# A change to a kernel

A Trainium2 kernel in raw Bass. Each change is traced through the code before it is run; then its result is given, and at the end why.

## The inputs

From the reference program:

~~~python
kernel_name = 'mk_decoder_postln_d2_seqx_r8_89e35b'
~~~

The reference program's inputs, by name, type and shape:

~~~text
x: float32 [32, 128, 128]
ctx_1024: float32 [32, 128, 128]
mask_BxS2_ff1: float32 [32, 128]
L0_attn_Wq: float32 [128, 128]
L0_attn_Wk: float32 [8, 128]
L0_attn_Wv: float32 [8, 128]
L0_xattn_Wq: float32 [128, 128]
L0_xattn_Wk: float32 [128, 128]
L0_xattn_Wv: float32 [128, 128]
L0_xattn_Wo: float32 [128, 128]
L0_ffn_wqkv: float32 [2, 128, 1536]
L0_ffn_q_scale: float32 [2, 64]
L0_ffn_k_scale: float32 [2, 64]
L0_ffn_wo: float32 [2, 512, 128]
L0_ffn_ln_g: float32 [2, 128]
L0_ffn_ln_b: float32 [2, 128]
L0_ffn_w1: float32 [2, 128, 682]
L0_ffn_b1: float32 [2, 682]
L0_ffn_w2: float32 [2, 341, 128]
L0_ffn_b2: float32 [2, 128]
L1_attn_W_kv_down: float32 [128, 128]
L1_attn_W_k_up: float32 [128, 128]
L1_attn_W_v_up: float32 [128, 128]
L1_attn_W_q: float32 [128, 128]
L1_attn_W_q_rope: float32 [128, 32]
L1_attn_W_k_rope: float32 [128, 32]
L1_attn_W_o: float32 [128, 128]
L1_xattn_wq: float32 [128, 128]
L1_xattn_wk: float32 [128, 128]
L1_xattn_wv: float32 [128, 128]
L1_xattn_ln_gamma: float32 [128]
L1_xattn_ln_beta: float32 [128]
L1_xattn_dense_w: float32 [128, 128]
L1_xattn_dense_b: float32 [128]
L1_ffn_in_proj_w: float32 [4, 384, 128]
L1_ffn_in_proj_b: float32 [4, 384]
L1_ffn_out_proj_w: float32 [4, 128, 128]
L1_ffn_out_proj_b: float32 [4, 128]
L1_ffn_ln1_w: float32 [4, 128]
L1_ffn_ln1_b: float32 [4, 128]
L1_ffn_lin1_w: float32 [4, 512, 128]
L1_ffn_lin1_b: float32 [4, 512]
L1_ffn_lin2_w: float32 [4, 128, 512]
L1_ffn_lin2_b: float32 [4, 128]
L1_ffn_ln2_w: float32 [4, 128]
L1_ffn_ln2_b: float32 [4, 128]
L1_ffn_gate_w: float32 [4, 128]
L1_ffn_gate_b: float32 [4]
~~~

## The kernel

This version passes the check below. Parts that the changes do not touch are left out, as marked.

~~~python
import numpy as np
import concourse.bass as bass
from concourse import mybir
F32 = mybir.dt.float32
F32R = mybir.dt.float32r
U32 = mybir.dt.uint32
BF16 = mybir.dt.bfloat16
ACT = mybir.ActivationFunctionType
ALU = mybir.AluOpType
AXX = mybir.AxisListType.X
B, S, D = 32, 128, 128
G = 4
NG = B // G
H, HD = 16, 8
HU = 4
NU = H // HU
LH, LD, WINDOW = 8, 64, 64
# ... lines 18 to 30 left out
def bcast(ap, dim, n):
    a = ap.unsqueeze(dim)
    shape = list(a.shape)
    shape[dim] = n
    return a.broadcast_to(shape)
# ... lines 36 to 38 left out
        self.sem = nc.alloc_semaphore(name)
# ... lines 40 to 42 left out
class Signals:
# ... lines 44 to 72 left out
        self.scaled = self.new(nc, "scaled")
# ... lines 74 to 82 left out
        self.ebias = self.new(nc, "ebias")
# ... lines 84 to 90 left out
        self.xs_ready = self.new(nc, "xs_ready")
        self.ht_ready = self.new(nc, "ht_ready")
        self.q_sq = self.new(nc, "q_sq")
        self.k_sq = self.new(nc, "k_sq")
        self.q_rot = self.new(nc, "q_rot")
        self.k_rot = self.new(nc, "k_rot")
        self.q_ss = self.new(nc, "q_ss")
        self.k_ss = self.new(nc, "k_ss")
        self.q_norm = self.new(nc, "q_norm")
        self.k_norm = self.new(nc, "k_norm")
        self.q_turned = self.new(nc, "q_turned")
        self.k_turned = self.new(nc, "k_turned")
        self.floored = self.new(nc, "floored")
        self.powered = self.new(nc, "powered")
        self.parts_added = self.new(nc, "parts_added")
        self.biased = self.new(nc, "biased")
        self.x_shifted = self.new(nc, "x_shifted")
# ... lines 108 to 116 left out
        self.scored = self.new(nc, "scored")
        self.maxed = self.new(nc, "maxed")
        self.shifted = self.new(nc, "shifted")
        self.exped = self.new(nc, "exped")
        self.turned = self.new(nc, "turned")
        self.pt_ready = self.new(nc, "pt_ready")
        self.mixed = self.new(nc, "mixed")
        self.inverted = self.new(nc, "inverted")
        self.divided = self.new(nc, "divided")
        self.added = self.new(nc, "added")
        self.on_turned = self.new(nc, "on_turned")
        self.ot_ready = self.new(nc, "ot_ready")
        self.projected = self.new(nc, "projected")
        self.xn_ready = self.new(nc, "xn_ready")
        self.x_turned = self.new(nc, "x_turned")
# ... lines 132 to 135 left out
        self.k_done = self.new(nc, "k_done")
        self.v_done = self.new(nc, "v_done")
        self.q_ready = self.new(nc, "q_ready")
        self.k_ready = self.new(nc, "k_ready")
        self.v_ready = self.new(nc, "v_ready")
        self.stats = self.new(nc, "stats")
        self.means = self.new(nc, "means")
        self.spread = self.new(nc, "spread")
        self.vars = self.new(nc, "vars")
        self.rstd = self.new(nc, "rstd")
        self.nmean = self.new(nc, "nmean")
# ... lines 147 to 159 left out
        self.second.stats, self.second.means, self.second.spread = self.stats2, self.means2, self.spread2
        self.second.vars, self.second.rstd, self.second.nmean = self.vars2, self.rstd2, self.nmean2
# ... lines 162 to 169 left out
    def close(self, **counts):
        for signal in self.all:
            signal.base += counts.get(signal.name, 0)
# ... lines 173 to 197 left out
def pipeline(eng, n, depth, step, first=0):
    head = (depth - 1) + (depth - 1) % 2
    for k in range(first, head):
        step(k, k % 2, [0 <= k - d < n for d in range(depth)])
    with eng.Fori(head // 2, n // 2) as i:
        for p in range(2):
            step(i * 2 + p, p, [True] * depth)
    for k in range(n, n + depth - 1):
        step(k, k % 2, [0 <= k - d < n for d in range(depth)])
# ... lines 207 to 230 left out
def dyn(start, size):
    return slice(start, start + size) if isinstance(start, int) else bass.ds(start, size)
# ... lines 233 to 263 left out
class Projection:
# ... lines 265 to 303 left out
                pe.transpose(m.ps[4][:, 0:S], self.bv, m.c("ident")).then_inc(s.bv_turned.sem, 1)
# ... lines 305 to 362 left out
    def close(self):
        s = self.s
        s.close(q_done=NG, k_done=NG, v_done=NG, q_ready=NG, k_ready=NG, v_ready=NG)
        if self.bv is not None:
            s.close(bv_turned=1, bv_ready=1, ob_made=1, ob_ready=1)
        if self.turn:
            s.close(x_turned=NG, xt_ready=NG)
        if self.ln:
            s.close(stats=NG, means=NG, spread=NG, vars=NG, rstd=NG, nmean=NG, xn_ready=NG)
        if self.ctx is not None:
            for q in range(2):
                s.ct_loaded[q].base += 16 * (NG // 2)
# ... lines 375 to 378 left out
class Attention:
    def __init__(self, m, s, front, *, causal, scale, w_out, target, loaded=None, previous=None, following=None):
        self.m, self.s, self.front, self.causal, self.scale, self.w_out, self.target = m, s, front, causal, scale, w_out, target
        self.loaded, self.previous, self.following = loaded, previous, following
# ... lines 383 to 453 left out
    def tensor(self, pe):
# ... lines 455 to 459 left out
        def scores(t):
# ... lines 461 to 466 left out
            for r in range(NU):
                for j in range(HU):
                    rows = slice(32 * j, 32 * j + 32)
                    last = pe.matmul(m.ps[j][:, r * S:(r + 1) * S], m.Qd[rows, t.slot, r, t.half],
                                     m.Kd[rows, t.slot, r, t.half], start=not causal, stop=True,
                                     skip_group_check=True)
# ... lines 473 to 495 left out
                pe.transpose(m.ps[6][:, S:2 * S], m.ON[:, t.par, :], m.c("ident")).then_inc(s.on_turned.sem, 1)
# ... lines 497 to 501 left out
                pe.transpose(m.ps[6][:, 0:S], m.M[:, t.par, :], m.c("ident")).then_inc(s.m_turned.sem, 1)
# ... lines 503 to 537 left out
    def scalar(self, act):
        m, s, front, scale, w_out = self.m, self.s, self.front, self.scale, self.w_out
        def exp(t, u):
            act.wait_ge(*s.logits(2 * t.b + u + 1))
            act.wait_ge(*s.mixed(t.b - 1 + u))
            act.activation(m.PTS[:, (2 * t.at + u) % 3], m.banks[:, 4:6, :], ACT.Exp, scale=scale).then_inc(s.exped.sem, 1)
# ... lines 544 to 626 left out
    def close(self):
        m, s, w_out = self.m, self.s, self.w_out
        self.front.close()
        s.close(hi_ready=NC, lo_ready=2 * NC, v_staged=B, scored=B, maxed=2 * B, m_split=B, m_rest=B, m_turned=B, blocked=HU * B,
                m_ready=B, logits=2 * B, exped=2 * B, mixed=B, oe_ready=B, o_turned=B, inverted=B, divided=B, added=B)
        for slot in range(RING // 2):
            s.stacked[slot].base += CHUNK * len(range(slot, NC, RING // 2))
        for par in range(2):
            s.m_stacked[par].base += 16 * (B // 2)
        if w_out is not None:
            s.close(on_turned=B, ot_ready=B, projected=B)
def wide_attention(nc, m, s, *, causal, scale, wide, w_out, target):
# ... lines 639 to 644 left out
    with nc.Block() as block:
# ... lines 646 to 681 left out
        def _(pe):
            def mix(b, q, r):
                pe.wait_ge(*s.pt_ready(b * NU + r + 1))
                if r == 0:
                    pe.wait_ge(*s.v_staged(b + 1))
                    pe.wait_ge(*s.oe_ready(b))
                for j in range(HU):
                    last = pe.matmul(m.ps[6][32 * j:32 * j + 32, r * S:(r + 1) * S], m.VSW[:, q, r * HU + j, :],
                                     m.PT[:, r % 2, j * S:(j + 1) * S], start=True, stop=True,
                                     skip_group_check=True)
                last.then_inc(s.mixed.sem, 1)
# ... lines 693 to 715 left out
                        pe.transpose(m.ps[7][:, 0:S], m.ON[:, q, :], m.c("ident")).then_inc(s.on_turned.sem, 1)
# ... lines 717 to 733 left out
        def _(act):
            def evacuate(b, r):
                act.wait_ge(*s.turned(b * NU + r + 1))
                act.wait_ge(*s.mixed(b * NU + r - 1))
                act.activation(m.PT[:, r % 2, :], m.ps[4 + r % 2][:, :], ACT.Copy).then_inc(s.pt_ready.sem, 1)
            def exp(b, r):
                act.wait_ge(*s.shifted(b * NU + r + 1))
                act.activation(m.PR[:, r, :], m.PR[:, r, :], ACT.Exp, scale=scale).then_inc(s.exped.sem, 1)
# ... lines 742 to 763 left out
        def _(dve):
# ... lines 765 to 789 left out
            def divide(b, p):
                dve.wait_ge(*s.inverted(b + 1))
                if w_out is not None:
                    dve.wait_ge(*s.on_turned(b - 1))
                dve.tensor_tensor(m.ON[:, p, :].rearrange("p (h d) -> p h d", h=H), o[:, :, 0:HD],
                                  bcast(m.rs[:, :], 2, HD), ALU.mult).then_inc(s.divided.sem, 1)
            def add(b, p):
                x = m.X[:, dyn(b, 1), :].rearrange("p a d -> p (a d)")
                if w_out is not None:
                    dve.wait_ge(*s.projected(b + 1))
                    src = m.ps[7][:, 0:D]
                else:
                    dve.wait_ge(*s.divided(b + 1))
                    src = m.ON[:, p, :]
                dst = x if target == "x" else m.QT[:, dyn(b * S, S)]
                dve.tensor_tensor(dst, src, x, ALU.add).then_inc(s.added.sem, 1)
# ... lines 806 to 827 left out
    s.close(hi_ready=B, lo_ready=B, staged=B, v_staged=B, scored=NU * B, maxed=NU * B, shifted=NU * B, exped=NU * B, turned=NU * B,
            pt_ready=NU * B, mixed=NU * B, oe_ready=B, o_turned=B, inverted=B, divided=B, added=B)
    if w_out is not None:
        s.close(on_turned=B, ot_ready=B, projected=B)
def ln_stats(dve, m, s, g, p, n, src, eps, halves=False):
    for j in range(n):
        last = dve.bn_stats(m.st[:, p, j, :], src(j))
    last.then_inc(s.stats.sem, 1)
    dve.wait_ge(*s.stats(g + 1))
# ... lines 837 to 839 left out
    dve.scalar_tensor_tensor(m.cv[:, p, 0:n], st[:, :, 2], eps * D, st[:, :, 5], ALU.add,
                             ALU.add).then_inc(s.means.sem, 1)
    dve.wait_ge(*s.means(g + 1))
    if halves:
        dve.tensor_tensor(m.sm[:, p, 0:n], m.sm[:, p, 0:n], m.c("minus_half")[:, 0:n], ALU.mult)
    dve.scalar_tensor_tensor(m.dd[:, p, 0:n], m.df[:, p, 0:n], 0.25, m.df[:, p, 0:n], ALU.mult,
                             ALU.mult).then_inc(s.spread.sem, 1)
    dve.wait_ge(*s.spread(g + 1))
    dve.scalar_tensor_tensor(m.ve[:, p, 0:n], m.cv[:, p, 0:n], 1.0 / D, m.dd[:, p, 0:n], ALU.mult,
                             ALU.add).then_inc(s.vars.sem, 1)
def ln_apply(dve, m, s, g, p, n, src, dst):
    dve.wait_ge(*s.rstd(g + 1))
    dve.scalar_tensor_tensor(m.nm[:, p, 0:n], m.sm[:, p, 0:n], -0.5, m.rv[:, p, 0:n], ALU.mult,
                             ALU.mult).then_inc(s.nmean.sem, 1)
    dve.wait_ge(*s.nmean(g + 1))
    for j in range(n):
        last = dve.tensor_scalar(dst(j), src(j), m.rv[:, p, j:j + 1], m.nm[:, p, j:j + 1], ALU.mult, ALU.add)
    return last
def ln_halves(dve, m, s, g, p, n, src, eps):
    dve.wait_ge(*s.nmean(g - 1))
    ln_stats(dve, m, s, g, p, n, src, eps, halves=True)
def ln_scales(pool, m, s, g, p, n):
    rstd_on(pool, m, s, g, p, n)
    pool.wait_ge(*s.rstd(g + 1))
    pool.tensor_tensor(m.nm[:, p, 0:n], m.sm[:, p, 0:n], m.rv[:, p, 0:n], ALU.mult).then_inc(s.nmean.sem, 1)
def ln_finish(act, m, s, g, p, n, src, dst):
    act.wait_ge(*s.nmean(g + 1))
    for j in range(n):
        last = act.activation(dst(j), src(j), ACT.Identity, bias=m.nm[:, p, j:j + 1], scale=m.rv[:, p, j:j + 1])
    return last
def rstd_on(pool, m, s, g, p, n):
    pool.wait_ge(*s.vars(g + 1))
    pool.tensor_tensor(m.rv[:, p, 0:n], m.ve[:, p, 0:n], m.c("minus_half")[:, 0:n], ALU.pow).then_inc(s.rstd.sem, 1)
def local_presets(nc, m, s):
    fields, half = m.local, LD // 2
    with nc.Block() as block:
# ... lines 876 to 879 left out
        def _(dve):
            dve.wait_ge(m.rest_loaded, 16)
            for d in range(DEPTH):
                for i, (co, si, sc, factor) in enumerate((("qcos", "qsin", "qs", 8.0), ("kcos", "ksin", "ks", 1.0))):
                    sc = m.w(f"f{d}_{sc}")
                    dve.scalar_tensor_tensor(fields.straight[:, d, i, :], m.c(co), factor, sc, ALU.mult, ALU.mult)
                    dve.scalar_tensor_tensor(fields.swapped[:, d, i, 0:half], m.c(si)[:, 0:half], factor,
                                             sc[:, half:LD], ALU.mult, ALU.mult)
                    dve.scalar_tensor_tensor(fields.swapped[:, d, i, half:LD], m.c(si)[:, half:LD], factor,
                                             sc[:, 0:half], ALU.mult, ALU.mult)
        @block.gpsimd
# ... lines 891 to 897 stand in the diff
        self.m, self.s, self.d, self.previous, self.following = m, s, d, previous, None
    def sync(self, sp):
        pass
    def hand_over(self, program, eng):
        bases = self.s.mark()
        self.close()
        program(eng)
        self.s.back_to(bases)
# ... lines 906 to 939 stand in the diff
        def project_to(bank, at, q, done):
            pe.matmul(m.ps[bank][:, :], fields.HT[:, q, :], wqkv[:, at * LH * LD:(at + 1) * LH * LD],
# ... lines 942 to 962 stand in the diff
                for i in range(4):
# ... lines 964 to 1016 stand in the diff
                              start=True, stop=False, skip_group_check=True)
                for i in range(W):
                    for w in range(2):
                        rows = slice(64 * w, 64 * w + 64)
                        last = pe.matmul(m.ps[4 + w][:, i * S:(i + 1) * S], fields.QT[rows, i, :],
# ... lines 1022 to 1033 stand in the diff
                    last = pe.matmul(m.ps[3][:, 0:D], fields.OT[:, i * S:(i + 1) * S], wo[:, i * D:(i + 1) * D],
                                     start=i == 0, stop=i == 3)
                last.then_inc(s.projected.sem, 1)
            if isinstance(k, int) and k == B + 1:
                self.hand_over(self.following.first_shift, pe)
            if isinstance(k, int) and k == B + 3:
                self.hand_over(self.following.first_turn, pe)
        pipeline(pe, B, 5, step)
    def scalar(self, act):
        m, s, fields = self.m, self.s, self.m.local
        def squares(i, a, done, summed, squared):
# ... lines 1045 to 1083 stand in the diff
                act.wait_ge(*s.v_done(k - 1))
# ... lines 1085 to 1101 stand in the diff
    def vector(self, dve):
        m, s, fields = self.m, self.s, self.m.local
        half, straight, swapped = LD // 2, fields.straight[:, self.d], fields.swapped[:, self.d]
        def rotate(i, a, squared, used, rotated):
            dve.wait_ge(*squared(a + 1))
            dve.wait_ge(*used(a))
            src = m.ps[i][:, :].rearrange("p (h d) -> p h d", h=LH)
            dve.tensor_tensor(fields.T1[:, i].rearrange("p (h d) -> p h d", h=LH), src,
                              bcast(straight[:, i, :], 1, LH), ALU.mult)
            t2 = fields.T2[:, i].rearrange("p (h d) -> p h d", h=LH)
            dve.tensor_tensor(t2[:, :, 0:half], src[:, :, half:LD],
                              bcast(swapped[:, i, 0:half], 1, LH), ALU.mult)
            dve.tensor_tensor(t2[:, :, half:LD], src[:, :, 0:half],
                              bcast(swapped[:, i, half:LD], 1, LH), ALU.mult).then_inc(rotated.sem, 1)
# ... lines 1116 to 1143 stand in the diff
                dve.tensor_tensor(x, m.ps[3][:, 0:D], x, ALU.add).then_inc(s.added.sem, 1)
            if on[1]:
# ... lines 1146 to 1163 stand in the diff
                self.hand_over(self.following.first_norm, dve)
        pipeline(dve, B, 6, step)
    def close(self):
# ... lines 1167 to 1175 stand in the diff
        self.m, self.s, self.d = m, s, d
    def sync(self, sp):
        pass
    def shift(self, pe, k, p):
        m, s, f = self.m, self.s, self.m.mlp
        pe.wait_ge(*s.xs_ready(k + 1))
        pe.wait_ge(*s.xt_ready(k))
        pe.matmul(m.ps[0][:, 0:G * 64], m.c("shift"), f.XS[:, p, :, 64:D], start=True,
                  stop=True).then_inc(s.x_shifted.sem, 1)
    def turn(self, pe, k, p):
        m, s, f = self.m, self.s, self.m.mlp
        pe.wait_ge(*s.xn_ready(k + 1))
        for j in range(G):
            last = pe.transpose(m.ps[0][:, j * S:(j + 1) * S], f.XN[:, p, j, :], m.c("ident"))
        last.then_inc(s.x_turned.sem, 1)
    def turned(self, act, k, p):
        m, s, f = self.m, self.s, self.m.mlp
        act.wait_ge(*s.x_turned(k + 1))
        act.wait_ge(*s.a_done((k - 1) * NCH))
        act.activation(f.HT[:, p, :], m.ps[0][:, :], ACT.Identity, bias=m.w(f"f{self.d}_lb"),
                       scale=m.w(f"f{self.d}_lg")).then_inc(s.xt_ready.sem, 1)
    def stats(self, dve, k, p):
        m, s, f = self.m, self.s, self.m.mlp
        dve.wait_ge(*s.x_shifted(k + 1))
        dve.tensor_copy(f.XS[:, p, :, 64:D], m.ps[0][:, 0:G * 64].rearrange("p (j d) -> p j d", j=G)
                        ).then_inc(s.shift_in.sem, 1)
        dve.wait_ge(*s.shift_in(k + 1))
        dve.wait_ge(*s.x_turned(k - 1))
        ln_stats(dve, m, s, k, p, G, lambda j: f.XS[:, p, j, :], 1e-5)
        x = m.X[:, dyn(k * G, G), :]
        dve.tensor_tensor(x, x, bcast(m.w(f"f{self.d}_b2"), 1, G), ALU.add).then_inc(s.biased.sem, 1)
# ... lines 1207 to 1212 stand in the diff
        self.turn(pe, 0, 0)
    def first_turned(self, act):
        self.turned(act, 0, 0)
    def first_stats(self, dve):
        self.stats(dve, 0, 0)
    def first_norm(self, dve):
        self.norm(dve, 0, 0)
# ... lines 1220 to 1230 stand in the diff
        def step(k, p, on):
            if on[2]:
                pe.wait_ge(*s.gated((k - 1) * NCH))
                pe.wait_ge(*s.added(k - 2))
                for j in range(G):
                    for c, (at, n) in enumerate(HCH):
                        last = pe.matmul(m.ps[7][:, j * D:(j + 1) * D], f.HH[0:n, p, c, j * S:(j + 1) * S],
                                         w2[0:n, c * D:(c + 1) * D], start=c == 0, stop=c == NCH - 1,
                                         skip_group_check=True)
                last.then_inc(s.projected.sem, 1)
            if on[0]:
                self.shift(pe, k, p)
            if isinstance(k, int) and k == 1:
                pe.wait_ge(*s.added(0))
# ... lines 1245 to 1257 left out
    def scalar(self, act):
        m, s, f = self.m, self.s, self.m.mlp
        b1 = m.w(f"f{self.d}_b1")
        def step(k, p, on):
            if on[1]:
                for c, (at, n) in enumerate(HCH):
# ... lines 1264 to 1266 left out
                    act.activation(f.GT[0:n, c, :], m.ps[1 + c][0:n, :], ACT.Gelu,
                                   bias=b1[0:n, NCH + c:NCH + c + 1]).then_inc(s.gelued.sem, 1)
# ... lines 1269 to 1271 left out
    def vector(self, dve):
        m, s, f = self.m, self.s, self.m.mlp
        b1 = m.w(f"f{self.d}_b1")
        def step(k, p, on):
            if on[0]:
                self.stats(dve, k, p)
            for c, (at, n) in enumerate(HCH):
                if on[0] and c == 1:
                    self.norm(dve, k, p)
                if on[2] and c == 1:
                    g = k - 2
                    dve.wait_ge(*s.projected(g + 1))
                    dve.wait_ge(*s.biased(g + 1))
                    x = m.X[:, dyn(g * G, G), :]
                    dve.tensor_tensor(x, m.ps[7][:, :].rearrange("p (j d) -> p j d", j=G), x,
                                      ALU.add).then_inc(s.added.sem, 1)
                if on[1]:
                    q = 1 - p
                    u = (k - 1) * NCH + c
                    dve.wait_ge(*s.gelued(u + 1))
                    dve.wait_ge(*s.a_done(u + 1))
                    dve.wait_ge(*s.projected(k - 2))
                    dve.scalar_tensor_tensor(f.HH[0:n, q, c, :], m.ps[4 + c][0:n, :], b1[0:n, c:c + 1],
                                             f.GT[0:n, c, :], ALU.add, ALU.mult).then_inc(s.gated.sem, 1)
        pipeline(dve, NG, 3, step, 1)
    def close(self):
        s = self.s
        s.close(xs_ready=NG, biased=NG, stats=NG, means=NG, spread=NG, vars=NG, rstd=NG, nmean=NG, x_shifted=NG,
                shift_in=NG, xn_ready=NG, x_turned=NG, xt_ready=NG, g_done=NG * NCH, a_done=NG * NCH, gelued=NG * NCH,
                gated=NG * NCH, projected=NG, added=NG)
def normalize(nc, m, s, *, add=None, keep_to=None, out=None):
    x = lambda g, j: m.X[:, dyn(g * G + j, 1), :].rearrange("p a d -> p (a d)")
    with nc.Block() as block:
        @block.gpsimd
        def _(pool):
            def step(g, p, on):
                pool.wait_ge(*s.xn_ready(g - 1))
                ln_scales(pool, m, s, g, p, G)
            pipeline(pool, NG, 1, step)
        @block.vector
        def _(dve):
            def step(g, p, on):
                if add is not None:
                    dve.wait_ge(*s.xn_ready(g - 1))
# ... lines 1316 to 1321 left out
        def _(act):
            def step(g, p, on):
                ln_finish(act, m, s, g, p, G, (lambda j: x(g, j)) if add is None else (lambda j: m.XN2[:, p, j, :]),
                          lambda j: x(g, j)).then_inc(s.xn_ready.sem, 1)
                if keep_to is not None:
                    act.wait_ge(*s.xn_ready(g + 1))
                    act.activation(keep_to[:, dyn(g * G, G), :], m.X[:, dyn(g * G, G), :], ACT.Copy)
            written_out(NG, 1, 2, paired(step))
        if out is not None:
            @block.sync
            def _(sp):
                def step(g, p, on):
                    sp.wait_ge(*s.xn_ready(g + 1))
                    sp.dma_start(out[dyn(g * G, G), :, :].rearrange("b s d -> s b d"),
                                 m.X[:, dyn(g * G, G), :]).then_inc(s.stored.sem, 16)
                pipeline(sp, NG, 1, step)
                sp.wait_ge(*s.stored(16 * NG))
    s.close(stats=NG, means=NG, spread=NG, vars=NG, rstd=NG, nmean=NG, xn_ready=NG)
    if add is not None:
        s.close(summed=NG)
def project_latent(nc, m, s):
# ... lines 1343 to 1345 left out
    weights = {0: m.w("m_q"), 1: m.w("m_k")}
    with nc.Block() as block:
        @block.gpsimd
        def _(pool):
# ... lines 1350 to 1357 left out
            def step(k, p, on):
                if on[0]:
                    pool.wait_ge(*s.xn_ready(k))
# ... lines 1361 to 1368 left out
        def _(pe):
            def step(k, p, on):
                g, q = k - 1, 1 - p
                if on[1]:
# ... lines 1373 to 1384 left out
                    pe.wait_ge(*s.v_ready(g - 1))
# ... lines 1386 to 1388 left out
                    last.then_inc(s.v_done.sem, 1)
                if on[0]:
                    pe.wait_ge(*s.xn_ready(k + 1))
# ... lines 1392 to 1394 left out
                    last.then_inc(s.x_turned.sem, 1)
# ... lines 1396 to 1440 left out
    s.close(summed=NG, rotated=4 * NG, xn_ready=NG, x_kept=NG, c_done=NG, c_ready=NG, unit_done=6 * NG,
            unit_ready=6 * NG, v_done=NG, v_ready=NG, x_turned=NG, xt_ready=NG, stats=NG, means=NG, spread=NG,
            vars=NG, rstd=NG, nmean=NG)
# ... lines 1444 to 1532 left out
    s.close(v_done=NG, k_done=NG, q_done=NG, norm2=NG, scaled=3 * NG, based=NG, xn_ready=NG, x_turned=NG,
            xt_ready=NG, **{n: NG for n in ("stats", "means", "spread", "vars", "rstd", "nmean", "stats2",
                                                       "means2", "spread2", "vars2", "rstd2", "nmean2")})
    for q in range(2):
        s.ct_loaded[q].base += 16 * (NG // 2)
def linear_attention(nc, m, s):
# ... lines 1539 to 1543 left out
    spread = [a.rearrange("p (e b h n) -> p e b h n", e=HD, b=G, h=H)
# ... lines 1545 to 1778 left out
    s.close(g_steps=7, g_compared=5, g_rows=1, g_done=2, exped=1)
class ExpertMlp:
    def __init__(self, m, s, w, e, previous=None, following=None, load=None):
        self.m, self.s, self.w, self.e = m, s, w, e
        self.previous, self.following, self.load = previous, following, load
# ... lines 1784 to 1836 left out
    def tensor(self, pe):
        m, s, f, w, e, HH, ACC = self.m, self.s, self.f, self.w, self.e, self.HH, self.ACC
        def step(k, p, on):
            q = 1 - p
            if on[2]:
# ... lines 1842 to 1844 left out
                for j in range(G):
                    for c in range(CH):
                        last = pe.matmul(m.ps[5 + p][:, j * D:(j + 1) * D], HH[:, p, c, j * S:(j + 1) * S],
                                         w("l2")[:, c * D:(c + 1) * D], start=c == 0, stop=c == CH - 1,
                                         skip_group_check=True)
# ... lines 1850 to 1857 left out
            if on[0]:
                pe.wait_ge(*s.xn_ready(k + 1))
# ... lines 1860 to 1862 left out
                last.then_inc(s.x_turned.sem, 1)
        pipeline(pe, NG, 3, step)
    def scalar(self, act):
        m, s, f, w, e, HH, ACC = self.m, self.s, self.f, self.w, self.e, self.HH, self.ACC
        def step(k, p, on):
            if on[1]:
                g, q = k - 1, 1 - p
                act.wait_ge(*s.projected(g - 1))
                for c in range(CH):
                    act.wait_ge(*s.h_done(g * CH + c + 1))
                    act.activation(HH[:, q, c, :], m.ps[1 + c][:, :], ACT.Relu,
                                   bias=w("l1b")[:, c:c + 1]).then_inc(s.h_ready.sem, 1)
            if on[0]:
                act.wait_ge(*s.x_turned(k + 1))
                act.wait_ge(*s.h_done((k - 1) * CH))
                act.activation(f.XT[:, p, :], m.ps[0][:, :], ACT.Identity, bias=w("n1bc"),
                               scale=w("n1wc")).then_inc(s.xt_ready.sem, 1)
            if on[2] and (k < NG + 1 or self.following is None):
                g = k - 2
                act.wait_ge(*s.fin_scaled(g))
                ln_finish(act, m.second, s.second, g, p, G, lambda j: f.O[:, j, :],
                          lambda j: f.ON[:, j, :]).then_inc(s.norm2.sem, 1)
        written_out(NG, 3, 2, lambda i, q, on: step(2 * i + q, q, on))
    def vector(self, dve):
        m, s, f, w, e, HH, ACC = self.m, self.s, self.f, self.w, self.e, self.HH, self.ACC
        def add_rest(g, p):
            dve.wait_ge(*s.projected(g + 1))
# ... lines 1890 to 1895 left out
        def step(k, p, on):
# ... lines 1897 to 1911 left out
            if on[0]:
                dve.wait_ge(*s.x_turned(k - 1))
                dve.wait_ge(*s.scaled(k - 1))
                ln_apply(dve, m, s, k, p, G, yb, lambda j: f.U[:, p, j, :]).then_inc(s.xn_ready.sem, 1)
# ... lines 1916 to 1926 left out
    def close(self):
        s = self.s
        s.close(h_done=NG * CH, h_ready=NG * CH, nb_ready=1, **{n: NG for n in (
            "summed", "xn_ready", "scaled", "based", "norm2", "fin_scaled", "fin_added", "fin_based", "projected",
            "x_turned", "xt_ready", "res_added", "stats", "means", "spread", "vars", "rstd", "nmean", "stats2",
            "means2", "spread2", "vars2", "rstd2", "nmean2")})
# ... lines 1933 to 1937 left out
        names = "abcd"[:len(dims)]
        if len(dims) > 1:
            ap = ap.rearrange(f"p ({' '.join(names)}) -> p {' '.join(names)}", **dict(zip(names, dims)))
        views.append(ap)
        at += n
    assert at <= area.shape[1]
    return views
def local_buffers(area):
# ... lines 1946 to 1954 stand in the diff
    f.XS, f.XN, f.GT, f.HH = carve(area, [(2, G, D), (2, G, D), (3, G * S), (2, 3, G * S)])
    f.HT, = carve(turned, [(2, G * S)])
    return f
def program(nc, x, ctx_t, weights, experts, consts, out):
    m = Memory()
    sb = nc.alloc_sbuf_tensor
    m.W = sb("W", [128, WCOLS - WEARLY], F32)
    m.C = sb("C", [128, CKEPT], F32)
    m.X = sb("X", [S, B, D], F32)
    def c(name):
        at, n = CPLACE[name]
        return m.C[:, at:at + n]
    def w(name):
        at, n = WPLACE[name]
        return m.early[:, at:at + n] if at < WEARLY else m.W[:, at - WEARLY:at - WEARLY + n]
# ... lines 1970 to 1976 left out
    m.V = arena[:, 0:a0].rearrange("p (b h d) -> p b h d", b=B, h=H)
# ... lines 1978 to 1989 left out
    m.PR = ring[:, 3072:5120].rearrange("p (a c) -> p a c", a=4)
    m.PT = ring[:, 5120:6144].rearrange("p (a c) -> p a c", a=2)
# ... lines 1992 to 2000 left out
    m.ON = ring[:, 6144:6400].rearrange("p (a c) -> p a c", a=2)
    m.OT = ring[:, 6400:6528]
# ... lines 2003 to 2016 left out
    m.mlp = mlp_buffers(ring, m.XTA)
    m.mx = sb("mx", [128, 4, 4], F32)
    m.rs = sb("rs", [128, H], F32)
# ... lines 2020 to 2023 left out
    m.G = sb("gates", [128, B * E], F32)
# ... lines 2025 to 2027 left out
    m.banks = nc.alloc_psum_tensor("banks", [128, 8, 512], F32)
    m.ps = [m.banks[:, i, :] for i in range(8)]
# ... lines 2030 to 2036 left out
    with nc.Block() as block:
        @block.sync
        def _(sp):
            def sequences(i):
                some = slice(i * B // PARTS, (i + 1) * B // PARTS)
                sp.dma_start(m.X[:, some, :], x[some].rearrange("b s d -> s b d")).then_inc(x_loaded[i], 16)
            sp.dma_start(m.ring[:, 0:CCOLS - CKEPT], consts[:, CKEPT:CCOLS]).then_inc(w_loaded, 16)
            sp.dma_start(m.C[:, :], consts[:, 0:CKEPT]).then_inc(w_loaded, 16)
            sp.dma_start(m.early, weights[:, 0:WEARLY]).then_inc(early_loaded, 16)
# ... lines 2046 to 2070 left out
            dve.tensor_copy(m.ident_bf[:, :], m.c("ident"))
            dve.tensor_copy(m.causal_bf[:, :], m.ring[:, 0:S])
            dve.tensor_copy(m.band_bf[:, :], m.ring[:, S:2 * S]).then_inc(built, 1)
    s.close(preset=17)
# ... lines 2075 to 2106 left out
    for e in range(E):
# ... lines 2108 to 2112 left out
        mlp = ExpertMlp(m, s, we, e, previous=attention if e else None,
# ... lines 2114 to 2122 left out
    normalize(nc, m, s, add=m.XR, out=out)
# ... lines 2124 to 2222 left out
def kernel(**inputs):
# ... lines 2224 to 2226 left out
    weights, experts = pack_weights(a)
# ... lines 2228 to 2240 left out
~~~

## The check

Each version is built for the chip and then run in the instruction-level simulator with its race detector on. The run must end, and the outputs must be finite and agree with the reference within bounds. A version can fail by a data race, a semaphore race, a deadlock, NaN or inf, wrong values, a read of memory that it has not written, or a refusal by the build. The simulator fills memory that was never written with NaN and refuses most reads of bytes that still belong to an earlier tile.

## Change 1, to the kernel above

~~~diff
--- before.py
+++ after.py
@@ -891,7 +891,6 @@
         def _(pool):
             pool.memset(fields.HT[:, :, 0:1], 0.0)
             pool.memset(fields.least[:, :], 1e-24)
-            pool.memset(fields.V[:, :, :, LD:LD + 1], 1.0)
 W = LH // 2
 class LocalAttention:
     def __init__(self, m, s, d, previous=None):
@@ -906,34 +905,42 @@
     def gpsimd(self, pool):
         m, s, fields = self.m, self.s, self.m.local
         def step(k, p, on):
-            a = k - 1
-            if on[0]:
-                if isinstance(k, int) and self.previous is not None:
-                    pool.wait_ge(*s.added(1 - NG if k < 2 else 0))
-                if not isinstance(k, int) and self.previous is not None:
-                    pool.wait_ge(*s.added(0))
-                pool.wait_ge(*s.x_turned(k - 1))
-                pool.tensor_copy(fields.XS[:, p, :], m.X[:, dyn(k, 1), :].rearrange("p a d -> p (a d)")
-                                 ).then_inc(s.xs_ready.sem, 1)
+            a, b, c = k - 1, k - 2, k - 3
+            if isinstance(k, int) and k == B + 2:
+                self.hand_over(self.following.first_rstd, pool)
+            if on[2]:
+                pool.wait_ge(*s.floored(b + 1))
+                pool.wait_ge(*s.exped(2 * b - 2))
+                pool.tensor_tensor(fields.RN[:, p, :], fields.SS.rearrange("p i h -> p (i h)"),
+                                   m.c("minus_half")[:, 0:2 * LH], ALU.pow).then_inc(s.powered.sem, 1)
+                pool.wait_ge(*s.powered(b + 1))
+                pool.wait_ge(*s.parts_added(b + 1))
+                kn = fields.QN[:, p, 1].rearrange("p (h d) -> p h d", h=LH)
+                pool.tensor_tensor(kn, kn, bcast(fields.RN[:, p, LH:2 * LH], 2, LD),
+                                   ALU.mult).then_inc(s.k_norm.sem, 1)
             if on[1]:
                 pool.wait_ge(*s.q_rot(a + 1))
                 pool.wait_ge(*s.q_turned(a - 1))
                 pool.tensor_tensor(fields.QN[:, 1 - p, 0], fields.T1[:, 0], fields.T2[:, 0],
                                    ALU.add).then_inc(s.q_norm.sem, 1)
+            if on[3]:
+                pool.wait_ge(*s.inverted(c + 1))
+                weights = fields.PR[:, 0].rearrange("p (c s) -> p c s", c=W)
+                pool.tensor_tensor(weights, weights, bcast(m.rs[:, 0:W], 2, S), ALU.mult).then_inc(s.scaled.sem, 1)
+            if on[0]:
+                if self.previous is not None:
+                    pool.wait_ge(*s.added(1 - NG if isinstance(k, int) and k < G else 0))
+                pool.wait_ge(*s.x_turned(k - 1))
+                pool.tensor_copy(fields.XS[:, p, :], m.X[:, dyn(k, 1), :].rearrange("p a d -> p (a d)")
+                                 ).then_inc(s.xs_ready.sem, 1)
+            if on[1]:
                 pool.wait_ge(*s.k_rot(a + 1))
                 pool.wait_ge(*s.k_turned(a - 1))
                 pool.tensor_tensor(fields.QN[:, 1 - p, 1], fields.T1[:, 1], fields.T2[:, 1],
                                    ALU.add).then_inc(s.parts_added.sem, 1)
-                pool.wait_ge(*s.floored(a + 1))
-                pool.wait_ge(*s.exped(2 * a - 2))
-                pool.tensor_tensor(fields.RN[:, 1 - p, :], fields.SS.rearrange("p i h -> p (i h)"),
-                                   m.c("minus_half")[:, 0:2 * LH], ALU.pow).then_inc(s.powered.sem, 1)
-                pool.wait_ge(*s.powered(a + 1))
-                pool.wait_ge(*s.parts_added(a + 1))
-                kn = fields.QN[:, 1 - p, 1].rearrange("p (h d) -> p h d", h=LH)
-                pool.tensor_tensor(kn, kn, bcast(fields.RN[:, 1 - p, LH:2 * LH], 2, LD),
-                                   ALU.mult).then_inc(s.k_norm.sem, 1)
-        pipeline(pool, B, 2, step)
+            if isinstance(k, int) and k == B:
+                self.hand_over(self.following.first_copy, pool)
+        pipeline(pool, B, 4, step)
     def tensor(self, pe):
         m, s, fields = self.m, self.s, self.m.local
         wqkv, wo = m.w(f"f{self.d}_wqkv"), m.w(f"f{self.d}_wo")
@@ -942,21 +949,26 @@
                       start=True, stop=True).then_inc(done.sem, 1)
         def turn_probs(u):
             for c in range(W):
-                last = pe.transpose(m.ps[6 - 2 * u][:, c * S:(c + 1) * S], fields.PR[:, u, c * S:(c + 1) * S],
+                last = pe.transpose(m.ps[6 + u][:, c * S:(c + 1) * S], fields.PR[:, u, c * S:(c + 1) * S],
                                     m.c("ident"))
             last.then_inc(s.turned.sem, 1)
-        def mix(q, u):
-            for c in range(W):
-                last = pe.matmul(m.ps[7 if u == 0 else 2][:, c * (LD + 1):(c + 1) * (LD + 1)],
-                                 fields.PT[:, u, c * S:(c + 1) * S], fields.V[:, q, 2 * c + u, :],
-                                 start=True, stop=True)
-            last.then_inc(s.mixed.sem, 1)
         def step(k, p, on):
             a, b, c, e, q = k - 1, k - 2, k - 3, k - 4, 1 - p
             if on[1]:
                 pe.wait_ge(*s.ht_ready(k))
                 pe.wait_ge(*s.q_rot(a))
                 project_to(0, 0, q, s.q_done)
+                pe.wait_ge(*s.k_rot(a))
+                project_to(1, 1, q, s.k_done)
+            if on[4]:
+                pe.wait_ge(*s.v_ready(e + 1))
+                pe.wait_ge(*s.pt_ready(2 * e + 2))
+                for i in range(W):
+                    for w in range(2):
+                        last = pe.matmul(m.ps[6][64 * w:64 * w + 64, i * S:(i + 1) * S], fields.V[:, p, 2 * i + w, :],
+                                         fields.PT[:, w, i * S:(i + 1) * S], start=True, stop=True,
+                                         skip_group_check=True)
+                last.then_inc(s.mixed.sem, 1)
             if on[2]:
                 pe.wait_ge(*s.q_norm(b + 1))
                 pe.wait_ge(*s.added(k - 4))
@@ -964,53 +976,33 @@
                     last = pe.transpose(m.ps[3][:, i * S:(i + 1) * S], fields.QN[:, p, 0, i * S:(i + 1) * S],
                                         m.c("ident"))
                 last.then_inc(s.q_turned.sem, 1)
-            if on[3]:
-                pe.wait_ge(*s.exped(2 * c + 1))
-                pe.wait_ge(*s.pt_ready(2 * c - 1))
-                turn_probs(0)
-            if on[1]:
-                pe.wait_ge(*s.k_rot(a))
-                project_to(1, 1, q, s.k_done)
             if isinstance(k, int) and k == 2:
                 pe.wait_ge(*s.added(0))
             if on[2]:
                 pe.wait_ge(*s.k_norm(b + 1))
-                pe.wait_ge(*s.divided(2 * c - 1))
+                pe.wait_ge(*s.pt_ready(2 * e + 1))
                 for i in range(4):
                     last = pe.transpose(m.ps[7][:, i * S:(i + 1) * S], fields.QN[:, p, 1, i * S:(i + 1) * S],
                                         m.c("ident"))
                 last.then_inc(s.k_turned.sem, 1)
+                pe.wait_ge(*s.v_ready(b))
+                project_to(2, 2, p, s.v_done)
             if on[3]:
-                pe.wait_ge(*s.exped(2 * c + 2))
+                pe.wait_ge(*s.divided(c + 1))
+                if on[2]:
+                    pe.wait_ge(*s.k_ready(b + 1))
                 turn_probs(1)
             if on[0]:
                 pe.wait_ge(*s.xs_ready(k + 1))
                 pe.wait_ge(*s.q_rot(k))
                 pe.transpose(m.ps[0][:, 0:S], fields.XS[:, p, :], m.c("ident")).then_inc(s.x_turned.sem, 1)
-            if on[2]:
-                pe.wait_ge(*s.v_ready(b))
-                pe.wait_ge(*s.divided(2 * c))
-                project_to(2, 2, p, s.v_done)
             if on[3]:
-                pe.wait_ge(*s.v_ready(c + 1))
-                pe.wait_ge(*s.pt_ready(2 * c + 1))
-                pe.wait_ge(*s.divided(2 * c - 1))
-                if on[2]:
-                    pe.wait_ge(*s.k_ready(b + 1))
-                mix(q, 0)
-            if on[4]:
-                pe.wait_ge(*s.divided(2 * e + 2))
-                pe.wait_ge(*s.added(e))
-                if on[2]:
-                    pe.wait_ge(*s.q_ready(b + 1))
-                for i in range(4):
-                    last = pe.transpose(m.ps[3][:, i * S:(i + 1) * S], fields.ON[:, i * S:(i + 1) * S],
-                                        m.c("ident"))
-                last.then_inc(s.on_turned.sem, 1)
+                pe.wait_ge(*s.scaled(c + 1))
+                pe.wait_ge(*s.ot_ready(e + 1))
+                turn_probs(0)
             if on[2]:
                 pe.wait_ge(*s.q_ready(b + 1))
                 pe.wait_ge(*s.k_ready(b + 1))
-                pe.wait_ge(*s.pt_ready(2 * b))
                 pe.wait_ge(*s.exped(2 * b))
                 for w in range(2):
                     pe.matmul(m.ps[4 + w][:, :], m.ident_bf[:, :], bcast(m.band_bf[:, :], 1, W),
@@ -1022,12 +1014,6 @@
                                          fields.KT[rows, i, :], start=False, stop=i == W - 1,
                                          skip_group_check=True)
                 last.then_inc(s.scored.sem, 1)
-            if on[3]:
-                pe.wait_ge(*s.pt_ready(2 * c + 2))
-                if on[2]:
-                    pe.wait_ge(*s.v_ready(b + 1))
-                pe.wait_ge(*s.divided(2 * c))
-                mix(q, 1)
             if on[4]:
                 pe.wait_ge(*s.ot_ready(e + 1))
                 for i in range(4):
@@ -1045,39 +1031,46 @@
             act.wait_ge(*done(a + 1))
             act.wait_ge(*summed(a))
             act.activation(fields.SQ[:, i], m.ps[i][:, :], ACT.Square).then_inc(squared.sem, 1)
-        def exp(b, p, u):
-            act.wait_ge(*s.biased(2 * b + u + 1))
-            act.wait_ge(*s.turned(2 * b + u - 1))
-            for c in range(W):
-                h = 2 * c + u
-                last = act.activation(fields.PR[:, u, c * S:(c + 1) * S], m.ps[4 + u][:, c * S:(c + 1) * S],
-                                      ACT.Exp, bias=fields.bias[:, u, c:c + 1], scale=fields.RN[:, p, h:h + 1])
+        def exp(c, p, u):
+            act.wait_ge(*s.biased(2 * c + u + 1))
+            act.wait_ge(*s.turned(2 * c))
+            act.wait_ge(*s.inverted(c))
+            for i in range(W):
+                h = 2 * i + u
+                last = act.activation(fields.PR[:, u, i * S:(i + 1) * S], m.ps[4 + u][:, i * S:(i + 1) * S],
+                                      ACT.Exp, bias=fields.bias[:, u, i:i + 1], scale=fields.RN[:, p, h:h + 1],
+                                      accum_out=fields.sums[:, u, i:i + 1])
             last.then_inc(s.exped.sem, 1)
         def evacuate(c, u):
-            act.wait_ge(*s.turned(2 * c + u + 1))
-            act.wait_ge(*s.mixed(2 * c + u - 1))
-            act.activation(fields.PT[:, u, :], m.ps[6 - 2 * u][:, :], ACT.Copy).then_inc(s.pt_ready.sem, 1)
+            act.wait_ge(*s.turned(2 * c + 2 - u))
+            act.wait_ge(*s.mixed(c))
+            act.activation(fields.PT[:, u, :], m.ps[6 + u][:, :], ACT.Copy).then_inc(s.pt_ready.sem, 1)
         def step(k, p, on):
             a, b, c, e = k - 1, k - 2, k - 3, k - 4
             if on[1]:
                 squares(0, a, s.q_done, s.q_ss, s.q_sq)
             if on[3]:
+                exp(c, 1 - p, 0)
                 exp(c, 1 - p, 1)
+            if on[1]:
+                squares(1, a, s.k_done, s.k_ss, s.k_sq)
             if on[2]:
                 act.wait_ge(*s.q_turned(b + 1))
                 act.wait_ge(*s.scored(b))
                 act.activation(fields.QT[:, :, :].rearrange("p c s -> p (c s)"), m.ps[3][:, :],
                                ACT.Copy).then_inc(s.q_ready.sem, 1)
-            if on[3]:
-                evacuate(c, 0)
-            if on[1]:
-                squares(1, a, s.k_done, s.k_ss, s.k_sq)
-            if on[2]:
                 act.wait_ge(*s.k_turned(b + 1))
                 act.activation(fields.KT[:, :, :].rearrange("p c s -> p (c s)"), m.ps[7][:, :],
                                ACT.Copy).then_inc(s.k_ready.sem, 1)
-            if on[3]:
-                evacuate(c, 1)
+            if on[4]:
+                act.wait_ge(*s.mixed(e + 1))
+                act.wait_ge(*s.projected(e))
+                act.activation(fields.OT[:, :], m.ps[6][:, :], ACT.Copy).then_inc(s.ot_ready.sem, 1)
+            if on[2]:
+                act.wait_ge(*s.v_done(b + 1))
+                act.wait_ge(*s.mixed(b - 1))
+                act.activation(fields.V[:, p, :, :], m.ps[2][:, :].rearrange("p (h d) -> p h d", h=LH),
+                               ACT.Copy).then_inc(s.v_ready.sem, 1)
             if on[0]:
                 act.wait_ge(*s.x_turned(k + 1))
                 act.wait_ge(*s.k_done(k - 1))
@@ -1085,17 +1078,9 @@
                 act.activation(fields.HT[0:64, p, :], m.ps[0][0:64, 0:S], ACT.Copy)
                 act.activation(fields.HT[64:128, p, 1:S], m.ps[0][64:128, 0:S - 1],
                                ACT.Copy).then_inc(s.ht_ready.sem, 1)
-            if on[2]:
-                act.wait_ge(*s.v_done(b + 1))
-                act.wait_ge(*s.mixed(2 * b - 2))
-                act.activation(fields.V[:, p, :, 0:LD], m.ps[2][:, :].rearrange("p (h d) -> p h d", h=LH),
-                               ACT.Copy).then_inc(s.v_ready.sem, 1)
-            if on[4]:
-                act.wait_ge(*s.on_turned(e + 1))
-                act.wait_ge(*s.projected(e))
-                act.activation(fields.OT[:, :], m.ps[3][:, :], ACT.Copy).then_inc(s.ot_ready.sem, 1)
-            if on[2]:
-                exp(b, p, 0)
+            if on[3]:
+                evacuate(c, 1)
+                evacuate(c, 0)
             if isinstance(k, int) and k == B + 3:
                 self.hand_over(self.following.first_turned, act)
         pipeline(act, B, 5, step)
@@ -1116,28 +1101,22 @@
         def sums(i, summed):
             dve.tensor_reduce(fields.SS[:, i], fields.SQ[:, i].rearrange("p (h d) -> p h d", h=LH), AXX,
                               ALU.add).then_inc(summed.sem, 1)
-        def soft(b, p, u):
-            dve.wait_ge(*s.scored(b + 1))
-            dve.wait_ge(*s.biased(2 * b + u - 1))
+        def soft(c, p, u):
+            dve.wait_ge(*s.scored(c + 1))
+            dve.wait_ge(*s.biased(2 * c + u - 1))
             dve.tensor_reduce(fields.most[:, u, :], m.ps[4 + u][:, :].rearrange("p (c s) -> p c s", c=W), AXX,
                               ALU.max, negate=True).then_inc(s.maxed.sem, 1)
-            dve.wait_ge(*s.maxed(2 * b + u + 1))
-            dve.wait_ge(*s.powered(b + 1))
-            dve.wait_ge(*s.exped(2 * b + u - 1))
+            dve.wait_ge(*s.maxed(2 * c + u + 1))
+            dve.wait_ge(*s.powered(c + 1))
+            dve.wait_ge(*s.exped(2 * c + u - 1))
             inverse = fields.RN[:, p, 0:LH].rearrange("p (c w) -> p w c", w=2)
             dve.tensor_tensor(fields.bias[:, u, :], fields.most[:, u, :], inverse[:, u],
                               ALU.mult).then_inc(s.biased.sem, 1)
-        def divide(c, u):
-            dve.wait_ge(*s.mixed(2 * c + u + 1))
-            o = m.ps[7 if u == 0 else 2][:, 0:W * (LD + 1)].rearrange("p (c d) -> p c d", c=W)
-            dve.reciprocal(m.rs[:, u * W:(u + 1) * W], o[:, :, LD]).then_inc(s.inverted.sem, 1)
-            dve.wait_ge(*s.inverted(2 * c + u + 1))
-            dve.wait_ge(*s.on_turned(c))
-            dve.tensor_tensor(fields.ON[:, :].rearrange("p (c w d) -> p w c d", c=W, w=2)[:, u],
-                              o[:, :, 0:LD], bcast(m.rs[:, u * W:(u + 1) * W], 2, LD),
-                              ALU.mult).then_inc(s.divided.sem, 1)
         def step(k, p, on):
-            a, b, c = k - 1, k - 2, k - 3
+            a, c = k - 1, k - 3
+            if on[3]:
+                soft(c, 1 - p, 0)
+                soft(c, 1 - p, 1)
             if on[5]:
                 dve.wait_ge(*s.projected(k - 4))
                 x = m.X[:, dyn(k - 5, 1), :].rearrange("p a d -> p (a d)")
@@ -1146,18 +1125,20 @@
                 rotate(0, a, s.q_sq, s.q_norm, s.q_rot)
                 dve.wait_ge(*s.powered(a))
                 sums(0, s.q_ss)
+            if on[3]:
+                dve.wait_ge(*s.exped(2 * c + 2))
+                dve.wait_ge(*s.scaled(c))
+                dve.wait_ge(*s.divided(c))
+                dve.reciprocal(m.rs[:, 0:LH], fields.sums.rearrange("p u c -> p (u c)")).then_inc(s.inverted.sem, 1)
+                dve.wait_ge(*s.inverted(c + 1))
+                weights = fields.PR[:, 1].rearrange("p (c s) -> p c s", c=W)
+                dve.tensor_tensor(weights, weights, bcast(m.rs[:, W:LH], 2, S), ALU.mult).then_inc(s.divided.sem, 1)
+            if on[1]:
                 rotate(1, a, s.k_sq, s.parts_added, s.k_rot)
                 sums(1, s.k_ss)
                 dve.wait_ge(*s.k_ss(a + 1))
                 dve.tensor_tensor(fields.SS[:, :, :], fields.SS[:, :, :], fields.least.rearrange(
                     "p (i h) -> p i h", i=2), ALU.max).then_inc(s.floored.sem, 1)
-            if on[3]:
-                divide(c, 0)
-            if on[2]:
-                soft(b, p, 0)
-                soft(b, p, 1)
-            if on[3]:
-                divide(c, 1)
             if isinstance(k, int) and k == B + 1:
                 self.hand_over(self.following.first_stats, dve)
             if isinstance(k, int) and k == B + 2:
@@ -1167,9 +1148,9 @@
         s = self.s
         s.close(xs_ready=B, x_turned=B, ht_ready=B, q_done=B, k_done=B, v_done=B, q_sq=B, k_sq=B, q_rot=B, k_rot=B,
                 q_ss=B, k_ss=B, q_norm=B, k_norm=B, q_turned=B, k_turned=B, q_ready=B, k_ready=B, v_ready=B,
-                scored=B, maxed=2 * B, biased=2 * B, exped=2 * B, turned=2 * B, pt_ready=2 * B, mixed=2 * B,
-                inverted=2 * B, divided=2 * B, on_turned=B, ot_ready=B, projected=B, added=B, floored=B,
-                powered=B, parts_added=B)
+                scored=B, maxed=2 * B, biased=2 * B, exped=2 * B, turned=2 * B, pt_ready=2 * B, mixed=B,
+                inverted=B, scaled=B, divided=B, ot_ready=B, projected=B, added=B, floored=B, powered=B,
+                parts_added=B)
 NCH = len(HCH)
 class GatedMlp:
     def __init__(self, m, s, d):
@@ -1207,6 +1188,15 @@
     def norm(self, dve, k, p):
         m, s, f = self.m, self.s, self.m.mlp
         ln_apply(dve, m, s, k, p, G, lambda j: f.XS[:, p, j, :], lambda j: f.XN[:, p, j, :]).then_inc(s.xn_ready.sem, 1)
+    def copy(self, pool, g, p):
+        m, s, f = self.m, self.s, self.m.mlp
+        pool.wait_ge(*s.xn_ready(g - 1))
+        pool.wait_ge(*s.added((g + 1) * G - B))
+        pool.tensor_copy(f.XS[:, p], m.X[:, dyn(g * G, G), :]).then_inc(s.xs_ready.sem, 1)
+    def first_copy(self, pool):
+        self.copy(pool, 0, 0)
+    def first_rstd(self, pool):
+        rstd_on(pool, self.m, self.s, 0, 0, G)
     def first_shift(self, pe):
         self.shift(pe, 0, 0)
     def first_turn(self, pe):
@@ -1220,11 +1210,10 @@
     def gpsimd(self, pool):
         m, s, f = self.m, self.s, self.m.mlp
         def step(g, p, on):
-            pool.wait_ge(*s.xn_ready(g - 1))
-            pool.wait_ge(*s.added((g + 1) * G - B))
-            pool.tensor_copy(f.XS[:, p], m.X[:, dyn(g * G, G), :]).then_inc(s.xs_ready.sem, 1)
-            rstd_on(pool, m, s, g, p, G)
-        pipeline(pool, NG, 1, step)
+            if on[0]:
+                self.copy(pool, g, p)
+                rstd_on(pool, m, s, g, p, G)
+        pipeline(pool, NG, 3, step, 1)
     def tensor(self, pe):
         m, s, f = self.m, self.s, self.m.mlp
         w1, w2 = (m.w(f"f{self.d}_{n}") for n in ("w1", "w2"))
@@ -1946,9 +1935,9 @@
     C = LH * LD
     f = Memory()
     (f.straight, f.swapped, f.XS, f.HT, f.SQ, f.T1, f.T2, f.SS, f.RN, f.QN, f.QT, f.KT, f.V, f.PR, f.PT,
-     f.ON, f.OT, f.least, f.most, f.bias
+     f.OT, f.least, f.most, f.bias, f.sums
      ) = carve(area, [(2, 2, LD), (2, 2, LD), (2, D), (2, S), (2, C), (2, C), (2, C), (2, LH), (2, 2 * LH), (2, 2, C),
-        (4, S), (4, S), (2, LH, LD + 1), (2, C), (2, C), (C,), (C,), (2 * LH,), (2, LH // 2), (2, LH // 2)])
+        (4, S), (4, S), (2, LH, LD), (2, C), (2, C), (C,), (2 * LH,), (2, LH // 2), (2, LH // 2), (2, LH // 2)])
     return f
 def mlp_buffers(area, turned):
     f = Memory()
~~~

### Trace

1. The diff in order, without judgement.
- Presets: the memset of `fields.V[..., LD:LD+1]` goes.
- Pool step: depth 2 becomes 4. `powered` and `k_norm` move to `b=k-2`. A new `scaled` multiplies `PR[:,0]` by `m.rs[:,0:W]`. `first_rstd` is handed over at B+2 and `first_copy` at B.
- PE: probabilities go to banks 6 and 7. The mix becomes V.T @ PT into bank 6. The `on_turned` block goes, with its waits `divided(2e+2)`, `added(e)` and `q_ready(b+1)`.
- ACT: `accum_out=fields.sums`, both exps at `c`, evacuation u=1 then u=0, and OT copied from bank 6.
- DVE: `soft` moves to `c`, with one reciprocal of `sums` and `divided` on `PR[:,1]`.
- `close` counts: mixed, inverted, scaled and divided are each B.
- GatedMlp: pool `copy`, `first_copy`, `first_rstd`, and a pipeline starting at 1.
- Buffers: ON goes, V loses its extra column, and sums is added.

2. Space and first writers. The area changes by -16 (V), -512 (ON) and +8 (sums) columns, so it shrinks. `sums` gets 4 columns for each u from the exps, and DVE waits `exped(2*c+2)` before `reciprocal`. The V ones column has no reader left. This closes.

3. Pool indices. At k=2, b=0: `floored(1)`, `exped(-2)`, RN slot 0. At k=10, b=8: `exped(14)` covers items 0 to 6, and slot 0 was last read by exp of item 6. DVE `sums` for `a` waits `powered(a)`, so SS is free. QN slot p for b equals the slot 1-p written for a one step earlier. The exp reads RN slot 1-p at c=k-3, which has that parity. This closes.

4. Are `rs`, `sums` and PR protected? DVE waits `scaled(c)` and `divided(c)` before the next reciprocal. ACT waits `inverted(c)` before overwriting sums and `turned(2*c)` before overwriting PR. Pool waits `inverted(c+1)`, which follows both exps. `sums "p u c -> p (u c)"` places u=0 in columns 0 to 3 and u=1 in 4 to 7, matching both multiplies. This closes.

5. Banks 6 and 7. Turn order is u=1 and then u=0, giving turned 2c+1 and 2c+2; `turned(2*c + 2 - u)` agrees. The k transposes at k=10 wait `pt_ready(13)`, which is evacuation of item 6, u=1. `turn_probs(1)` waits `k_ready(b+1)`; at k=B+2 that bank was already released by the score wait at B+1. Bank 6: the mix for e waits `pt_ready(2e+2)`, and `turn_probs(0)` waits `ot_ready(e+1)`. This closes.

6. Mix shape. `fields.V[:, p, 2i+w, :]` is [128,64] and PT is [128,128], so the output is 64 partitions from 0 or 64, with 128 columns inside one 2 KiB bank. Each matmul is its own group, so cleared bits do no harm. Row 64w+d of block i is head 2i+w, the layout the transposed ON had. V slot p at b=k-2 was last read by item e=k-4, and ACT waits `mixed(b - 1)`, which is e+1 items. This closes.

7. Could the step lock? At k=10, PE projects and mixes, ACT squares and exps, and DVE's soft needs `scored(8)` from PE step 9. `divided(8)` needs those exps, `scaled(8)` follows `inverted(8)`, and pool then issues the copy for `x_turned`. ACT reaches OT before HT, so `ot_ready` does not depend on the x transpose. No cycle appears.

8. Handover. `first_copy` waits `added(4-32)` on the advanced base, which is four added sequences. `first_rstd` at pool B+2 needs `vars` from DVE's `first_stats` at the end of B+1, before DVE's B+2 work. The MLP pool runs k=1, then 2 to 7, then two idle steps. Bank 0 is free for `first_shift`: pool waited `q_rot(B)` before the copy. This closes.

9. The removed block in PE took `pe.wait_ge(*s.added(e))` with it. Bank 3 holds the projection, which DVE reads in `dve.tensor_tensor(x, m.ps[3][:, 0:D], x, ALU.add)`. What now stops the projection of e from overwriting bank 3 before item e-1 is added?
- Middle, k=10, e=6: `on[2]` holds, and the q transpose waits `added(k - 4)` = `added(6)`, covering items 0 to 5. Ordered.
- k=B+1=33: `on[2]` still holds with b=31, and `added(29)` covers items 0 to 28; e=29. Ordered.
- k=B+2=34, e=30: `on[2]` is false. `on[3]` waits `divided(32)`. DVE step 34 issues the add of item 29 before that divided operation, and DVE is strict FIFO. Ordered through `divided`.
- k=B+3=35, e=31: `on[2]` and `on[3]` are false. PE's remaining waits are `v_ready(32)`, `pt_ready(64)` and `ot_ready(32)`.

10. Does any of those three carry the add of item 30? That add is DVE's at k=35, waiting `projected(31)`. ACT's `v_ready(32)` and `pt_ready(64)` come from steps 33 and 34. `ot_ready(32)` comes at step 35 after `mixed(32)` and `projected(31)`, neither of which DVE signals. ACT's `first_turned` and PE's `first_turn` come later. Therefore PE's `start=i == 0` write for item 31 and DVE's read for item 30 both follow `projected(31)`, with nothing between them. They touch `m.ps[3][:, 0:D]` on all 128 partitions. The Trainium skill's PSUM page says that a TensorE write and a VectorE access on one bank and quadrant must be ordered by semaphore, and that hardware does not arbitrate.

11. Is the missing wait in an unseen line? The diff prints the `on[4]` block from `pe.wait_ge(*s.ot_ready(e + 1))` through `for i in range(4):`, and the listing continues with the matmul and `projected` increment. No added wait stands there.

12. Weighing. Space, slots, counts and handovers closed. The open place is the last trip of the pipeline, k=35, where bank 3 is rewritten without waiting for item 30's residual add. The missing order holds on every schedule, although bytes may happen to survive when DVE is early. The race detector should report bank 3, PE matmul against DVE add.

Verdict before the run: it fails with a data race (chance of passing: 8 in 100).

### Result

The version failed with a data race.

~~~text
PsumBankConflict: PSUM bank conflict (core 0): Activation READ(banks) and the earlier DVE READ(banks) both use PSUM bank 4, partitions 0-31, and nothing orders them: the earlier instruction is DVE instruction #1146 and engine Activation is only synchronized with DVE instructions through #1145.
Prior Instruction I-10120 : DVE TensorReduce wait:S[biased]>=69 out=[dt.float32@arena_set+10816:[[20480, 128], [1, 4]]] in=[dt.float32@banks_set+2048:[[4096, 128], [128, 4], [1, 128]]] op=AluOpType.max axis=AxisListType.X negate=True  update:S[maxed]++1
Current Instruction I-9234 : ACT Activation wait:S[inverted]>=103 out=[dt.float32@arena_set+8240:[[20480, 128], [1, 128]], dt.float32@arena_set+10832:[[20480, 128], [1, 1]]] in=[dt.float32@banks_set+2048:[[4096, 128], [1, 128]], dt.float32@arena_set+10824:[[20480, 128], [1, 1]], dt.float32@arena_set+4128:[[20480, 128], [1, 1]], 0] func=ActivationFunctionType.Exp 
~~~

## Trying a fix

The message pairs DVE's `soft` reduce and ACT's `exp`, both u=0, on bank 4. ACT's `inverted>=103` fits c=31 with base 72; DVE's `biased>=69` is `biased(61)` with base 8, the same item. Moving `soft` from `b` to `c` put item 31 in DVE step B+2, but `first_stats` still runs at B+1 and increments `biased`. The count is then 62+1=63 above base, so ACT's `biased(63)` passes before the reduce. The handover's increment must follow both `soft` increments. Moving it to B+2 keeps the shared counter and DVE's own waits exact; splitting off the increment would need more code. Separately, steps 9 and 10 hold: the deleted `added(e)` leaves the bank 3 write of item 31 unordered with item 30's add, so PE needs that wait again.

~~~diff
--- before.py
+++ after.py
@@ -1016,4 +1016,5 @@
                 last.then_inc(s.scored.sem, 1)
             if on[4]:
+                pe.wait_ge(*s.added(e))
                 pe.wait_ge(*s.ot_ready(e + 1))
                 for i in range(4):
@@ -1140,7 +1141,6 @@
                 dve.tensor_tensor(fields.SS[:, :, :], fields.SS[:, :, :], fields.least.rearrange(
                     "p (i h) -> p i h", i=2), ALU.max).then_inc(s.floored.sem, 1)
-            if isinstance(k, int) and k == B + 1:
+            if isinstance(k, int) and k == B + 2:
                 self.hand_over(self.following.first_stats, dve)
-            if isinstance(k, int) and k == B + 2:
                 self.hand_over(self.following.first_norm, dve)
         pipeline(dve, B, 6, step)
~~~

All 64 attention increments of `biased` now precede the handed-over one, and `added(e)` orders the last bank 3 write. The new risk is a lock: pool's `first_rstd` now waits for the end of DVE step B+2. That DVE step needs only `powered` and `scaled` from pool through B+1 and scores from PE step B+1, so no cycle appears. Counts and space are unchanged. A further hidden fault in the reordered stages or left-out lines remains possible. Chance of passing: 85 in 100.

The patched version passed the check.

The run confirms the two edits together; neither was tested alone, and the patched version was not run on a chip. The patch cures the counter fault by order. It gives up running the statistics before item 31's softmax. Pool's `scaled` for item 31 stands behind `first_rstd`, and so behind the statistics, in both versions; now it also comes after DVE's `divided` for item 31. The forecast's "needs only" is false: DVE step 34 also waits `exped(64)` and `projected(30)`, neither needing pool's step 34, and its `first_norm` waits for the `rstd` that pool's `first_rstd` raises in step 34. Nor does `first_rstd` wait for the end of DVE step B+2: it waits for the `vars` increment in `first_stats`, which comes before `first_norm`, so no cycle arises. The bases 8 and 72 were inferred.

## Why change 1 failed

The deciding rule, from the code: a wait for at least a count cannot tell whose increments it counts, so a later phase's increment of a shared semaphore must be ordered after the older phase's wait, or after the increments which that wait counts. Here the `biased` increment of `first_stats` was ordered after neither; in the patched version it follows both `soft` increments of item 31. In the kernel before, `soft(b, p, u)` ran at b=k-2, so item 31 was done in step 33 ahead of the handover.

A chip is harmed: the exp can use a stale `bias`, and the PSUM page lists ScalarE-read with VectorE-read on one bank and quadrant as a collision.

The trace in hindsight. The forecast of a race came by a wrong cause. Steps 9 and 10 decided it on bank 3; the message names bank 4, ACT exp against DVE reduce.

Step 4, "DVE waits `scaled(c)`", is right: the printed waits before the reciprocal are `exped(2 * c + 2)`, `scaled(c)` and `divided(c)`. `m.rs[:, 0:W]` is also protected by another way, because the exps wait `turned(2 * c)` and `turn_probs(0)` of item c-1 comes after PE's wait for that item's `scaled`. The patched version keeps this.

Step 8, "This closes", is false: it leaves out the `biased` increment in `first_stats`. Step 12, "counts and handovers closed", is false for the same reason. Step 12, "should report bank 3, PE matmul against DVE add", is false: bank 4, Activation against DVE.

The bank 3 fault of steps 9 and 10 recounts correctly, and the patched version orders it with `pe.wait_ge(*s.added(e))`. Whether it would have been reported alone was not run.

To carry over. When work moves to a later pipeline step past a handover to the next phase, list each semaphore the handed-over code increments, and check for each wait of the old phase still pending on it that the new increment is ordered after the wait or after the increments it counts.
